# A change to a kernel

A Trainium2 kernel in raw Bass. Each change is traced through the code before it is run; then its result is given, and at the end why.

## The inputs

From the reference program:

~~~python
kernel_name = 'mk_conv_attn_hybrid_d4_conv_nchw1024_r2_6c6211'
~~~

The reference program's inputs, by name, type and shape:

~~~text
x: float32 [1, 512, 32, 32]
L0_conv_log_A: float32 [32]
L0_conv_dt_w: float32 [1, 32]
L0_conv_dt_b: float32 [1]
L0_conv_ln_w: float32 [32, 32]
L0_conv_ln_b: float32 [32, 32]
L1_conv_log_A: float32 [32]
L1_conv_w_dt: float32 [1, 32]
L1_conv_b_dt: float32 [1]
L2_attn_ln_w: float32 [2, 512]
L2_attn_ln_b: float32 [2, 512]
L2_attn_in_proj_w: float32 [2, 2144, 512]
L2_attn_conv_w: float32 [2, 1088, 4]
L2_attn_conv_b: float32 [2, 1088]
L2_attn_dt_bias: float32 [2, 32]
L2_attn_A_log: float32 [2, 32]
L2_attn_D: float32 [2, 32]
L2_attn_rms_w: float32 [2, 1024]
L2_attn_out_proj_w: float32 [2, 512, 1024]
L2_ffn_weight: float32 [512, 512]
L3_attn_norm_w: float32 [512]
L3_attn_in_proj_w: float32 [2308, 512]
L3_attn_in_proj_b: float32 [2308]
L3_attn_A_log: float32 [4]
L3_attn_D: float32 [4]
L3_attn_dt_bias: float32 [4]
L3_attn_out_proj_w: float32 [512, 1024]
L3_attn_out_proj_b: float32 [512]
L3_ffn_gate_w: float32 [8, 512]
L3_ffn_w1: float32 [8, 512, 2048]
L3_ffn_b1: float32 [8, 2048]
L3_ffn_w2: float32 [8, 2048, 512]
L3_ffn_b2: float32 [8, 512]
~~~

## The kernel

This version passes the check below. Parts that the changes do not touch are left out, as marked.

~~~python
from contextlib import ExitStack
import numpy as np
import concourse.bass as bass
from concourse import mybir
P = 128
F32 = mybir.dt.float32
F16 = mybir.dt.float16
U32 = mybir.dt.uint32
ACT = mybir.ActivationFunctionType
ALU = mybir.AluOpType
AX = mybir.AxisListType
ds = bass.ds
SEQ, SIDE = 512, 32
TOK = SIDE * SIDE
TT = TOK // P
D = 512
KD = D // P
GROUPS = 32
DI = 1024
JD = DI // P
NS = 32
H2 = 32
LAYERS = 2
TAPS = 4
# ... lines 25 to 30 stand in the diff
        self.nc, self.ctx, self.ins, self.out = nc, ctx, ins, out
        self.stage_end = self.sem("stage_end")
        self.stage_sems = None
        self.t = self.sb("t_res", [P, TT, D])
        self.stats = self.sb("t_stats", [P, TT, 6])
        self.ident = self.sb("ident", [P, P])
        self.tri = self.sb("tri", [P, P])
        self.after = self.sb("after", [P, P])
        self.after16 = self.sb("after16", [P, P], F16)
        self.tri16 = self.sb("tri16", [P, P], F16)
        self.ones = self.sb("ones", [P, P])
        self.sel16 = self.sb("sel16", [H2, JD, P], F16)
# ... lines 43 to 47 left out
    def sb(self, name, shape, dt=F32, ctx=None):
        return (ctx or self.ctx).enter_context(self.nc.sbuf_tensor(name, shape, dt))
    def sem(self, name, ctx=None):
        return (ctx or self.ctx).enter_context(self.nc.semaphore(name))
    def stage_sem(self, name, used):
        used.append(self.sem(name, self.stage_sems))
# ... lines 54 to 59 left out
    def zero_tables(self, e, zero):
        e.memset(zero[:], 0.0).then_inc(self.zero_set, 1)
        e.wait_ge(self.zero_set, 1)
        e.dma_start(self.xs_dram[0:FILLED * P, :].rearrange("(b p) f -> p b f", p=P),
                    zero[:].unsqueeze(1).to_broadcast([P, FILLED, D])).then_inc(self.zero_out, 16)
        e.dma_start(self.ys_dram[TOPK * TT * P:(FILLED - 2) * P, :].rearrange("(b p) f -> p b f", p=P),
                    zero[:].unsqueeze(1).to_broadcast([P, FILLED - 2 - TOPK * TT, D])).then_inc(self.zero_out, 16)
    def apart(self, e):
        e.sem_inc(self.passed, 1)
# ... lines 69 to 77 left out
def stage_l01(core, ps):
    nc, ins, t = core.nc, core.ins, core.t
    cx = ExitStack()
    sb = lambda n, s, d=F32: core.sb(n, s, d, cx)
# ... lines 82 to 108 left out
    dec_hi, dec_lo = sb("dec_hi01", [H2, D], F16), sb("dec_lo01", [H2, D], F16)
# ... lines 110 to 115 left out
    par_in = sem("par01_in")
    dve_own = sem("dve_own01")
    act_own = sem("act_own01")
# ... lines 119 to 145 left out
    def sp(e):
        for j in range(KD):
            e.dma_start(xcm[:, j, :], ins["x_cm"][j * P:(j + 1) * P, :]).then_inc(x_cm_in, 16)
        for dst, name in ((selT, "c_selT"), (g16, "c_g16"), (onesn, "c_onesn"), (lnw, "ln2d_w"), (lnb, "ln2d_b"),
                          (dtw, "dt_w01"), (dtb, "dt_b01"), (loga, "log_A01")):
            e.dma_start(dst[:], ins[name]).then_inc(par_in, 16)
        core.load_consts(e)
        e.dma_start(t[:], ins["x_tm"].rearrange("(i p) f -> p i f", p=P)).then_inc(x_tm_in, 16)
    def dve(e):
        own = Chain(e, dve_own)
# ... lines 156 to 176 left out
        own(e.scalar_tensor_tensor(out=sh[:], in0=mv[:, :, 0], scalar=-1.0, in1=rc[:], op0=ALU.mult, op1=ALU.mult))
        for j in range(KD):
            e.tensor_scalar(xcm[:, j, :], xcm[:, j, :], rc[:, j:j + 1], sh[:, j:j + 1], ALU.mult, ALU.add).then_inc(x_hat, 1)
        e.wait_ge(par_in, PAR)
# ... lines 181 to 188 left out
        for i in range(TT):
            e.tensor_tensor(grp(xn[:, i, :]), grp(t[:, i, :]), per_group(mg), ALU.subtract).then_inc(centred, 1)
# ... lines 191 to 202 left out
    def scans(e, l):
# ... lines 204 to 208 left out
        e.tensor_tensor(dec_lo[:], dec[:], dec_hi[:], ALU.subtract).then_inc(dec_low, 1)
# ... lines 210 to 226 left out
    def act(e):
        own = Chain(e, act_own)
# ... lines 229 to 231 left out
        e.wait_ge(par_in, PAR)
# ... lines 233 to 256 left out
    def pe(e):
        e.wait_ge(par_in, PAR)
# ... lines 259 to 296 left out
MB_DPROJ = 2 * DI + 2 * NS + H2
# ... lines 298 to 303 left out
def stage_mamba(core, ps):
    nc, ins, t = core.nc, core.ins, core.t
    cx = ExitStack()
    sb = lambda n, s, d=F32: core.sb("mb_" + n, s, d, cx)
# ... lines 308 to 315 left out
    raw = [ring[:, b * MB_DPROJ:(b + 1) * MB_DPROJ] for b in range(2)]
# ... lines 317 to 327 left out
    E = sb("E", [P, MB_ER * 512])
# ... lines 329 to 338 left out
    S = sb("S", [NS, DI])
# ... lines 340 to 345 left out
    dve_own, act_own, pool_own = sem("dve_own"), sem("act_own"), sem("pool_own")
    layer_open = sem("layer_open")
    ring_free = sem("ring_free")
    par_in = sem("par_in")
    raw_in = [sem(f"raw_in{b}") for b in range(2)]
    w_hi, w_lo = sem("w_hi"), sem("w_lo")
    var_done, sd_done = sem("var_done"), sem("sd_done")
    un_done, turned, uf_done, uhi_done, ulo_done = (sem(n) for n in ("un_done", "turned", "uf_done", "uhi_done", "ulo_done"))
# ... lines 354 to 382 left out
    def sp(e):
        e.dma_start(kept, t[:]).then_inc(t_kept, 16)
        with e.Fori(0, LAYERS) as l:
            e.wait_ge(ring_free, l + 1)
            for n in range(MB_PIECES):
                if n == 2:
                    e.wait_ge(layer_open, l + 1)
                    e.dma_start(par[:], ins["m_par"][l, :, :]).then_inc(par_in, 16)
                if n >= 2:
                    e.wait_ge(w_hi, l * MB_PIECES + n - 1)
                    e.wait_ge(w_lo, l * MB_PIECES + n - 1)
                if n < KD:
                    e.dma_start(raw[n % 2], W_IN[l, n * P:(n + 1) * P, :]).then_inc(raw_in[n % 2], 16)
# ... lines 396 to 401 left out
    def dve(e):
        own = Chain(e, dve_own)
        def aggregate():
# ... lines 405 to 407 left out
            e.tensor_scalar(rstd[:], mv[:, :, 1], MB_EPS, None, ALU.add).then_inc(var_done, 1)
        def lower(l, n):
            e.wait_ge(w_hi, l * MB_PIECES + (n + 1))
            if n < KD:
                e.tensor_tensor(wi_lo[:, n, :], raw[n % 2], wi_hi[:, n, :], ALU.subtract).then_inc(w_lo, 1)
            else:
                for q in range(4):
                    j = 4 * (n - KD) + q
                    x = e.scalar_tensor_tensor(out=wo_lo[:, j, :], in0=raw[n % 2][:, q * D:(q + 1) * D],
                                               scalar=par[:, MB_RMSW + j:MB_RMSW + j + 1], in1=wo_hi[:, j, :],
                                               op0=ALU.mult, op1=ALU.subtract)
                x.then_inc(w_lo, 1)
        def split_u(l, i):
# ... lines 421 to 426 left out
            e.tensor_tensor(u_lo[:, :, i * P:(i + 1) * P], v, hi, ALU.subtract).then_inc(ulo_done, 1)
# ... lines 428 to 432 left out
        e.wait_ge(sd_done, 1)
# ... lines 434 to 441 left out
        e.tensor_scalar(rstd[:], mv[:, :, 1], MB_EPS, None, ALU.add).then_inc(var_done, 1)
        e.wait_ge(var_done, 2)
        e.tensor_copy(rv[:], mv[:, 0, 0:1]).then_inc(layer_open, 1)
        start = own.n
        with e.Fori(0, LAYERS) as l:
# ... lines 447 to 449 left out
            e.wait_ge(sd_done, l + 2)
            own(e.reciprocal(rstd[:], rstd[:]))
            for i in range(TT):
                e.tensor_scalar(un[:, i, :], h[:, i, :], mv[:, i, 0:1], rstd[:, i:i + 1], ALU.subtract, ALU.mult)\
                    .then_inc(un_done, 1)
            lower(l, 0)
            lower(l, 1)
            e.wait_ge(par_in, (l + 1) * 16)
# ... lines 458 to 473 left out
            e.tensor_tensor(la[:], dt[:], nega[:].unsqueeze(1).to_broadcast([P, TT, H2]), ALU.mult).then_inc(la_done, 1)
            e.wait_ge(la_done, l + 1)
            own(e.tensor_copy(la_hi[:], la[:]))
            e.tensor_tensor(la_lo[:], la[:], la_hi[:], ALU.subtract).then_inc(split_la, 1)
# ... lines 478 to 515 left out
            def lower_y(g):
                e.wait_ge(yhi_done, g + 1)
                e.tensor_tensor(y_lo[:], y, y_hi[:], ALU.subtract).then_inc(ylo_done, 1)
# ... lines 519 to 599 left out
    def act(e):
        own = Chain(e, act_own)
        def upper(l, n):
            e.wait_ge(raw_in[n % 2], l * (MB_PIECES // 2 * 16) + (n // 2 + 1) * 16)
            if n < KD:
                e.activation(wi_hi[:, n, :], raw[n % 2], ACT.Copy).then_inc(w_hi, 1)
            else:
                for q in range(4):
                    j = 4 * (n - KD) + q
                    x = e.activation(wo_hi[:, j, :], raw[n % 2][:, q * D:(q + 1) * D], ACT.Copy,
                                     scale=par[:, MB_RMSW + j:MB_RMSW + j + 1])
                x.then_inc(w_hi, 1)
# ... lines 612 to 917 left out
def stage_ffn(core, ps):
    nc, ins, t = core.nc, core.ins, core.t
    cx = ExitStack()
    sb = lambda n, s, d=F32: core.sb("f_" + n, s, d, cx)
# ... lines 922 to 934 left out
    amax, tscale, inv, mult = (sb(n, [P, TT]) for n in ("amax", "tscale", "inv", "mult"))
# ... lines 936 to 940 left out
    dve_own = sem("dve_own")
    var_done, sd_done, magic_set = sem("var_done"), sem("sd_done"), sem("magic_set")
    tern_done, wsc_done = sem("tern_done"), sem("wsc_done")
    w_tr, w_ev, wsc_mm = sem("w_tr"), sem("w_ev"), sem("wsc_mm")
    un_done, turned, hi_done, lo_done = (sem(n) for n in ("un_done", "turned", "hi_done", "lo_done"))
    h_mm, qa_done, q_done, q_tr, q_ev, o_mm, o_done, t_done = (
        sem(n) for n in ("h_mm", "qa_done", "q_done", "q_tr", "q_ev", "o_mm", "o_done", "t_done"))
# ... lines 948 to 955 left out
    def dve(e):
        own = Chain(e, dve_own)
# ... lines 958 to 960 left out
        e.tensor_scalar(rstd[:], mv[:, :, 1], 1e-5, None, ALU.add).then_inc(var_done, 1)
# ... lines 962 to 966 left out
        e.wait_ge(sd_done, 1)
        own(e.reciprocal(rstd[:], rstd[:]))
        def weights(j):
            e.tensor_scalar(diag[:, j, :], core.ident[:], scale[:, j:j + 1], None, ALU.mult)
            own(e.tensor_scalar(low[:, j, :], wn[:, j, :], nhalf[:, j:j + 1], None, ALU.is_lt))
            e.scalar_tensor_tensor(out=tern[:, j, :], in0=wn[:, j, :], scalar=half[:, j:j + 1], in1=low[:, j, :],
                                   op0=ALU.is_gt, op1=ALU.subtract).then_inc(tern_done, 1)
        def normalise(i):
            if i >= 2:
                e.wait_ge(turned, i - 1)
            e.tensor_scalar(un[:, i % 2, :], t[:, i, :], mv[:, i, 0:1], rstd[:, i:i + 1], ALU.subtract, ALU.mult)\
                .then_inc(un_done, 1)
# ... lines 979 to 981 left out
        def low_part(i):
# ... lines 983 to 985 left out
            e.tensor_tensor(u_lo[:, i % 2, :], ps[:, i % 2, :], u_hi[:, i % 2, :], ALU.subtract).then_inc(lo_done, 1)
# ... lines 987 to 1000 left out
        def update(i):
# ... lines 1002 to 1004 left out
            if i >= 2:
                e.wait_ge(t_done, i - 1)
            e.scalar_tensor_tensor(out=upd[:, i % 2, :], in0=ps[:, 6 + i % 2, :], scalar=tscale[:, i:i + 1],
                                   in1=wscale[:], op0=ALU.mult, op1=ALU.mult).then_inc(o_done, 1)
        def statistics(i):
            e.wait_ge(t_done, i + 1)
            e.bn_stats(core.stats[:, i, :], t[:, i, :])
        rounds((0, normalise), (1, low_part), (2, quantise), (3, update), (4, statistics))
    def act(e):
        e.wait_ge(var_done, 1)
        e.activation(rstd[:], rstd[:], ACT.Sqrt).then_inc(sd_done, 1)
# ... lines 1016 to 1033 left out
    def pool(e):
        e.memset(minus_magic[:], -FF_MAGIC).then_inc(magic_set, 1)
        for i in range(TT):
            e.wait_ge(o_done, i + 1)
            e.tensor_tensor(t[:, i, :], t[:, i, :], upd[:, i % 2, :], ALU.add).then_inc(t_done, 1)
    def pe(e):
        def turn(i):
            e.wait_ge(un_done, i + 1)
# ... lines 1042 to 1088 left out
AT_DPROJ = 2 * DI + AT_HN + 2 * AT_HN * NS
AT_CX, AT_CDT, AT_CBC = DI, 2 * DI, 2 * DI + AT_HN
AT_PIECES = 6
AT_RAWS = 4
def stage_l3(core, ps):
    nc, ins, t = core.nc, core.ins, core.t
    cx = ExitStack()
    sb = lambda n, s, d=F32: core.sb("ab_" + n, s, d, cx)
# ... lines 1097 to 1101 left out
    raw = [sb(f"raw{b}", [P, AT_DPROJ]) for b in range(AT_RAWS)]
# ... lines 1103 to 1115 left out
    E, gm, M = sb("E", [P, AT_HN, P]), sb("gm", [P, AT_HN, P]), sb("M", [P, AT_HN, P])
    xs, xdt, xe, dx = (sb(n, [P, DI]) for n in ("xs", "xdt", "xe", "dx"))
    zt, th, sz, y1, y = (sb(n, [P, DI]) for n in ("zt", "th", "sz", "y1", "y"))
    S = sb("S", [NS, DI])
    yT_hi, yT_lo = sb("yT_hi", [P, DI], F16), sb("yT_lo", [P, DI], F16)
    dve_own, act_own = sem("dve_own"), sem("act_own")
    par_in, rstd_done = sem("par_in"), sem("rstd_done")
# ... lines 1123 to 1132 left out
     xe_done, dx_done, y2_done, y3_done, y_done, yt_mm, yhi_done, ylo_done, out_mm, t_done) = (s[n] for n in names)
# ... lines 1134 to 1145 left out
    def sp_ahead(e):
        e.dma_start(nw[:], ins["a_nw"]).then_inc(nw_in, 16)
        for n in range(KD):
            e.dma_start(raw[n][:], ins["a_in_w"][n * P:(n + 1) * P, :]).then_inc(raw_in[n], 16)
    def sp(e):
        for dst, name in zip((inb, outb, alog, dpar, dtb), PARS):
            e.dma_start(dst[:], ins[name].partition_broadcast(P)).then_inc(par_in, 16)
        for n in range(KD, AT_PIECES):
            e.wait_ge(w_hi, n - AT_RAWS + 1)
            e.wait_ge(w_lo, n - AT_RAWS + 1)
# ... lines 1156 to 1158 left out
        e.wait_ge(w_hi, AT_PIECES)
        e.wait_ge(w_lo, AT_PIECES)
    PAR = 16 * len(PARS)
    def dve(e):
        own = Chain(e, dve_own)
# ... lines 1164 to 1166 left out
        e.tensor_scalar(rstd[:], mv[:, :, 1], AT_LN_EPS, None, ALU.add).then_inc(var_done, 1)
        e.wait_ge(sd_done, 1)
# ... lines 1169 to 1171 left out
        e.tensor_scalar(r2[:], v2[:], AT_RMS_EPS, None, ALU.add).then_inc(var_done, 1)
        e.wait_ge(sd_done, 2)
# ... lines 1174 to 1182 left out
        e.wait_ge(par_in, PAR)
# ... lines 1184 to 1190 left out
        own(e.scalar_tensor_tensor(out=dt[:], in0=dtx[:], scalar=0.0, in1=dtl[:], op0=ALU.max, op1=ALU.add))
        e.wait_ge(nega_done, 1)
        e.tensor_tensor(la[:], dt[:], nega[:].unsqueeze(1).to_broadcast([P, TT, AT_HN]), ALU.mult).then_inc(la_done, 1)
# ... lines 1194 to 1225 left out
        def statistics(i, g):
            e.wait_ge(t_done, g + 1)
            core.apart(e)
            e.bn_stats(core.stats[:, i, :], t[:, i, :])
        def body(i, first, last):
            g = i
            e.wait_ge(g_mm, g + 1)
            e.tensor_tensor(gm[:], ps[:, 6, :].rearrange("p (h t) -> p h t", h=AT_HN),
                            core.tri[:].unsqueeze(1).to_broadcast([P, AT_HN, P]), ALU.mult).then_inc(gm_done, 1)
# ... lines 1235 to 1252 left out
            e.tensor_tensor(yT_lo[:], two(2, 4), yT_hi[:], ALU.subtract).then_inc(ylo_done, 1)
# ... lines 1254 to 1264 left out
            e.scalar_tensor_tensor(out=t[:, i, :], in0=ps[:, 0, :], scalar=0.5, in1=t[:, i, :], op0=ALU.mult,
                                   op1=ALU.add).then_inc(t_done, 1)
# ... lines 1267 to 1269 left out
    def upper(e, n):
        e.wait_ge(raw_in[n % AT_RAWS], (n // AT_RAWS + 1) * 16)
        if n < KD:
            e.activation(wi_hi[:, n, :], raw[n % AT_RAWS][:], ACT.Copy, scale=nw[:, n:n + 1]).then_inc(w_hi, 1)
        else:
            j = 4 * (n - KD)
            e.activation(wo_hi[:, j:j + 4, :], raw[n % AT_RAWS][:, 0:4 * D].rearrange("p (j f) -> p j f", j=4), ACT.Copy)\
                .then_inc(w_hi, 1)
    def lower(e, n):
        e.wait_ge(w_hi, n + 1)
        if n < KD:
            e.scalar_tensor_tensor(out=wi_lo[:, n, :], in0=raw[n % AT_RAWS][:], scalar=nw[:, n:n + 1], in1=wi_hi[:, n, :],
                                   op0=ALU.mult, op1=ALU.subtract).then_inc(w_lo, 1)
        else:
            j = 4 * (n - KD)
            e.tensor_tensor(wo_lo[:, j:j + 4, :], raw[n % AT_RAWS][:, 0:4 * D].rearrange("p (j f) -> p j f", j=4),
                            wo_hi[:, j:j + 4, :], ALU.subtract).then_inc(w_lo, 1)
    def low_part(e, i):
        e.wait_ge(hi_done, i + 1)
        e.tensor_tensor(u_lo[:, :, i * P:(i + 1) * P], ps[:, i % 4, :].rearrange("p (k c) -> p k c", k=KD),
                        u_hi[:, :, i * P:(i + 1) * P], ALU.subtract).then_inc(lo_done, 1)
    def act(e):
        own = Chain(e, act_own)
        e.wait_ge(nw_in, 16)
        e.wait_ge(var_done, 1)
        e.activation(rstd[:], rstd[:], ACT.Sqrt).then_inc(sd_done, 1)
        e.wait_ge(var_done, 2)
        e.activation(r2[:], r2[:], ACT.Sqrt).then_inc(sd_done, 1)
        upper(e, 0)
        e.wait_ge(rstd_done, 1)
        def normalise(i):
            if i >= 2:
                e.wait_ge(turned, i - 1)
            e.activation(un[:, i % 2, :], t[:, i, :], ACT.Identity, bias=shift[:, i:i + 1], scale=rstd[:, i:i + 1])\
                .then_inc(un_done, 1)
# ... lines 1305 to 1315 left out
        e.wait_ge(par_in, PAR)
# ... lines 1317 to 1342 left out
    def pool(e):
        e.memset(S[:], 0.0).then_inc(zeroed, 1)
        e.wait_ge(zeroed, 1)
        e.wait_ge(un_done, TT)
        e.wait_ge(par_in, PAR)
        e.tensor_tensor(t[:], t[:], outb[:].unsqueeze(1).to_broadcast([P, TT, D]), ALU.add).then_inc(bias_added, 1)
# ... lines 1349 to 1363 left out
    def pe(e):
        for i in range(TT):
            e.wait_ge(un_done, i + 1)
# ... lines 1367 to 1371 left out
        e.wait_ge(w_lo, KD)
# ... lines 1373 to 1379 left out
        def project(i, out, col, width):
            for k in range(KD):
                for m, (a, b) in enumerate(((u_hi, wi_hi), (u_hi, wi_lo), (u_lo, wi_hi))):
                    x = e.matmul(out, a[:, k, ds(i * P, P)], b[:, k, col:col + width],
# ... lines 1384 to 1403 left out
        def body(i, first, last):
            g = i
            e.wait_ge(bc_done, g + 1)
            if first:
# ... lines 1408 to 1438 left out
            if not last:
# ... lines 1440 to 1447 left out
            if not last:
                project_z(i + 1, 1)
            e.wait_ge(ylo_done, g + 1)
            if not first:
                e.wait_ge(t_done, g)
# ... lines 1453 to 1457 left out
            if not last:
# ... lines 1459 to 1461 left out
EX_F = 2048
EX_FB = EX_F // P
EX_GB = 4
EX_FG = EX_FB // EX_GB
EX_PIECES = 8
EX_MAGIC = 1.5 * 2.0 ** 23
EX_LN_EPS = 1e-5
# ... lines 1469 to 1491 stand in the diff
    topi, topf = sb("topi", [P, TT, E], U32), sb("topf", [P, TT, E])
# ... lines 1493 to 1534 stand in the diff
        body(E - 2, 0, False)
        body(E - 1, 1, True)
    def load(e, m, q):
        e.dma_start(raw[q], ins["e_w"][ds(m * P, P), :]).then_inc(raw_in[q], 16)
    def sp_ahead(e):
        for m in range(2):
            load(e, m, m)
    def sp(e):
        for dst, name in PARS:
            e.dma_start(dst[:], ins[name]).then_inc(par_in, 16)
        for m in range(2, EX_PIECES):
            e.wait_ge(wlo_done, m - 1)
            load(e, m, m % 2)
        for q in range(EX_RAWS):
            if q < 2:
                e.wait_ge(wlo_done, EX_PIECES - 1 + q)
            if q == 0:
                e.wait_ge(scattered, 16 * TT * TOPK)
                e.wait_ge(xg_in, 16)
            load(e, EX_PIECES + q, q)
        with e.Fori(EX_PIECES // EX_RAWS + 1, E * EX_PIECES // EX_RAWS) as i:
            for q in range(EX_RAWS):
                e.wait_ge(wlo_done, i * EX_RAWS + (q - EX_RAWS + 1))
                load(e, i * EX_RAWS + q, q)
        for i in range(TT):
            e.wait_ge(t_done, TOPK * (i + 1))
            e.dma_start(core.out[i * P:(i + 1) * P, :], t[:, i, :]).then_inc(out_sent, 16)
        e.wait_ge(out_sent, 16 * TT)
    def dve(e):
        own = Chain(e, dve_own)
        e.sem_inc(hlo_done, HLO0)
        e.sem_inc(y_ev, YEV0)
# ... lines 1567 to 1569 left out
        e.tensor_scalar(rstd[:], mv[:, :, 1], EX_LN_EPS, None, ALU.add).then_inc(var_done, 1)
        e.wait_ge(sd_done, 1)
        own(e.reciprocal(rstd[:], rstd[:]))
        for i in range(TT):
            e.tensor_scalar(un[:, i, :], t[:, i, :], mv[:, i, 0:1], rstd[:, i:i + 1], ALU.subtract, ALU.mult)\
                .then_inc(un_done, 1)
        for n in range(len(EX_FIRST_AT)):
            lower(e, 0, 0, n, n % 2)
        wide = lambda x: x.unsqueeze(2).to_broadcast([P, TT, E])
        e.wait_ge(logits, 1)
        own(e.tensor_copy(lg[:], ps[:, 7, 0:TT * E].rearrange("p (i x) -> p i x", i=TT)))
        own(e.tensor_reduce(red[:], lg[:], AX.X, ALU.max))
        e.tensor_tensor(lg[:], lg[:], wide(red[:]), ALU.subtract).then_inc(max_done, 1)
        e.wait_ge(exp_done, 1)
        own(e.tensor_reduce(inv[:], pr[:], AX.X, ALU.add))
        own(e.reciprocal(inv[:], inv[:]))
        own(e.tensor_tensor(pr[:], pr[:], wide(inv[:]), ALU.mult))
        for i in range(TT):
            x = e.max(top[:, i, :], pr[:, i, :])
        own(x)
        for i in range(TT):
            x = e.max_index(topi[:, i, :], top[:, i, :], pr[:, i, :])
        own(x)
# ... lines 1593 to 1599 stand in the diff
        e.wait_ge(ranks, 1)
        own(e.tensor_copy(tot[:], ps[:, 6, 0:TT * E].rearrange("p (i x) -> p i x", i=TT)))
        for i in range(TT):
            own(e.tensor_tensor(before[:, i + 1, :], before[:, i, :], tot[:, i, :], ALU.add))
        own(e.tensor_scalar(nb[:], before[:, TT, :], 1.0 / P, 0.5 - 0.5 / P, ALU.mult, ALU.add))
        own(e.tensor_scalar(nb[:], nb[:], EX_MAGIC, None, ALU.add))
# ... lines 1606 to 1614 stand in the diff
        own(e.tensor_tensor(pos[:], pos[:], first_slot[:].unsqueeze(1).to_broadcast([P, TT, E]), ALU.add))
        for k in range(TOPK):
            own(e.tensor_tensor(pk[:], pick[k][:], pos[:], ALU.mult))
# ... lines 1618 to 1623 stand in the diff
        def add_bias(tiles):
            for i in tiles:
                e.wait_ge(b2_mm, i + 1)
                e.tensor_tensor(t[:, i, :], t[:, i, :], ps[:, i % 4, :], ALU.add).then_inc(b2_done, 1)
        for n in range(len(EX_FIRST_AT), EX_MIX_AT):
            lower(e, 0, 0, n, n % 2)
        add_bias(range(TT // 2))
        lower(e, 0, 0, EX_PIECES - 2, 0)
        add_bias(range(TT // 2, TT - 1))
        lower(e, 0, 0, EX_PIECES - 1, 1)
        add_bias((TT - 1,))
        e.wait_ge(b2_done, TT)
        e.sem_inc(h_taken, H_TAKEN0)
        lower_x(e, 0)
        def bias(x, s, j):
            e.wait_ge(h_mm, s * EX_FG + (j + 1))
            e.wait_ge(hlo_done, s * EX_FG + (j + 1))
            e.tensor_tensor(hb[:, j % 2, :].rearrange("p (c n) -> p c n", c=EX_GB),
                            ps[:, j, :].rearrange("p (c n) -> p c n", c=EX_GB),
                            b1[:, ds(x, 1), j * EX_GB:(j + 1) * EX_GB].rearrange("p o c -> p (o c)").unsqueeze(2)
                            .to_broadcast([P, EX_GB, P]), ALU.add).then_inc(h_taken, 1)
# ... lines 1645 to 1662 stand in the diff
            if k:
                e.wait_ge(t_done, n)
            e.scalar_tensor_tensor(out=t[:, i, :], in0=un[:, n % TT, :], scalar=top[:, i, k:k + 1], in1=t[:, i, :],
# ... lines 1666 to 1676 stand in the diff
            .then_inc(xlo_done, 1)
    def upper_x(e, s):
        e.wait_ge(turned, s + 1)
        e.copy(x_hi[:], ps[:, 4, :].rearrange("p (k n) -> p k n", k=KD)).then_inc(xhi_done, 1)
    def act(e):
# ... lines 1682 to 1688 stand in the diff
            e.wait_ge(turned0, i + 1)
            e.copy(hb[:, i % 2, :], ps[:, i % 2, :]).then_inc(copied0, 1)
            if i in EX_FIRST_AT:
                first_upper(EX_FIRST_AT.index(i))
        e.wait_ge(max_done, 1)
        e.activation(pr[:], lg[:], ACT.Exp).then_inc(exp_done, 1)
        for n in range(len(EX_FIRST_AT), EX_PIECES):
            if n == EX_MIX_AT:
                e.wait_ge(mix_turned, 1)
# ... lines 1698 to 1705 stand in the diff
                    e.wait_ge(y_mm, s + YMM0)
                e.activation(hb[:, j % 2, :], hb[:, j % 2, :], ACT.Silu).then_inc(silu_done, 1)
# ... lines 1708 to 1714 stand in the diff
                e.wait_ge(un_done, i + 1)
                if i >= 2:
                    e.wait_ge(copied0, i - 1)
                for k in range(KD):
                    x = e.transpose(ps[:, i % 2, k * P:(k + 1) * P], un[:, i, k * P:(k + 1) * P], core.ident[:])
                x.then_inc(turned0, 1)
            if i == 1:
                e.wait_ge(par_in, PAR)
            if i >= 1:
                e.wait_ge(copied0, i)
# ... lines 1725 to 1727 left out
        x.then_inc(logits, 1)
        e.wait_ge(mask_done, 1)
        m2 = mask[:].rearrange("p i x -> p (i x)")
        e.matmul(ps[:, 7, TT * E:2 * TT * E], core.tri[:], m2, start=True, stop=True)
        e.matmul(ps[:, 6, 0:TT * E], core.ones[:], m2, start=True, stop=True).then_inc(ranks, 1)
        e.wait_ge(mix_done, 1)
        for i in range(TT):
            x = e.transpose(ps[0:E, 6 + i // 4, (i % 4) * P:(i % 4 + 1) * P], mask[:, i, :], core.ident[:])
        x.then_inc(mix_turned, 1)
        e.wait_ge(mix_ev, 1)
        for i in range(TT):
            if i >= 4:
                e.wait_ge(b2_done, i - 3)
# ... lines 1741 to 1747 stand in the diff
            for k in range(KD):
# ... lines 1749 to 1756 stand in the diff
                e.wait_ge(h_taken, s * EX_FG + (j + 1))
                for c in range(EX_GB):
# ... lines 1759 to 1765 stand in the diff
            e.wait_ge(wlo_done, x * EX_PIECES + EX_PIECES)
            for j in range(EX_FG):
                e.wait_ge(hlo_done, s * EX_FG + (j + 1 + HLO0))
                if j == 0:
# ... lines 1770 to 1779 stand in the diff
        for i in range(TT):
            for k in range(TOPK):
                e.indirect_dma_start(out=xs_dram, out_offset=bass.IndirectOffsetOnAxis(ap=slot[:, k, i:i + 1], axis=0),
                                     in_=un[:, i, :], in_offset=None).then_inc(scattered, 16)
        e.wait_ge(scattered, 16 * TT * TOPK)
        def fetch(s):
            e.dma_start(xg[:], xs_dram[ds(s * P, P), :]).then_inc(xg_in, 16)
        fetch(0)
# ... lines 1788 to 1794 stand in the diff
            e.wait_ge(y_ev, s + 1 + YEV0)
            core.apart(e)
# ... lines 1797 to 1804 stand in the diff
        core.apart(e)
        for n in range(TOPK * TT):
            i, k = n // TOPK, n % TOPK
            if n >= TT:
                e.wait_ge(t_done, n - TT + 1)
            e.indirect_dma_start(out=un[:, n % TT, :], out_offset=None, in_=ys_dram[0:(FILLED - 2) * P, :],
# ... lines 1811 to 1813 left out
def program(nc, ins, out):
    with ExitStack() as ctx:
        core = Core(nc, ctx, ins, out)
        ps = ctx.enter_context(nc.psum_tensor("banks", [P, 8, 512], F32))
        stages = []
        before = ctx.enter_context(ExitStack())
        for make in (stage_l01, stage_mamba, stage_ffn, stage_l3, stage_moe):
# ... lines 1821 to 1825 left out
            stages.append(stage)
# ... lines 1827 to 1831 left out
        block = ctx.enter_context(nc.Block())
        @block.sync
        def _(sp):
            for k, stage in enumerate(stages):
# ... lines 1836 to 1839 left out
                sp.sem_inc(core.stage_end, 1)
        @block.scalar
        def _(act):
            for k, stage in enumerate(stages):
                open_stage(act, k)
                stage["act"](act)
                act.drain().then_inc(core.stage_end, 1)
        @block.vector
        def _(dve):
            for k, stage in enumerate(stages):
                open_stage(dve, k)
                stage["dve"](dve)
                dve.drain().then_inc(core.stage_end, 1)
        @block.gpsimd
        def _(pool):
            for k, stage in enumerate(stages):
# ... lines 1856 to 1861 left out
                pool.drain().then_inc(core.stage_end, 1)
        @block.tensor
        def _(pe):
            for k, stage in enumerate(stages):
                open_stage(pe, k)
                stage["pe"](pe)
                pe.drain().then_inc(core.stage_end, 1)
def shape_constants():
    k = np.arange(P)
    c = {"c_ident": np.eye(P, dtype=np.float32),
         "c_tri": (k[:, None] <= k[None, :]).astype(np.float32),
         "c_after": (k[:, None] > k[None, :]).astype(np.float32)}
    c["c_tri16"] = c["c_tri"].astype(np.float16)
    c["c_after16"] = c["c_after"].astype(np.float16)
    c["c_ones"] = np.ones((P, P), np.float32)
    r, j, p = np.arange(H2)[:, None, None], np.arange(JD)[None, :, None], k[None, None, :]
    c["c_sel16"] = (r == 4 * j + p // 32).astype(np.float16)
    c["c_selT"] = (np.arange(H2)[None, None, :] == 4 * j + k[:, None, None] // 32).astype(np.float32)
    per_group = SEQ // GROUPS
    c["c_g16"] = ((k[:, None] // per_group == k[None, :] // per_group) / per_group).astype(np.float32)
    c["c_onesn"] = np.full((P, P), 1 / (per_group * TOK), np.float32)
    signs = np.ones((1, 1))
# ... lines 1884 to 1890 stand in the diff
    columns = lambda a: a.reshape(LAYERS, -1, P).transpose(0, 2, 1)
    par = np.zeros((LAYERS, P, MB_NPAR), np.float32)
    conv_w, conv_b = i["L2_attn_conv_w"], i["L2_attn_conv_b"]
    par[:, :, MB_LNW:MB_LNW + KD] = columns(i["L2_attn_ln_w"])
    par[:, :, MB_LNB:MB_LNB + KD] = columns(i["L2_attn_ln_b"])
    par[:, :, MB_CVW:MB_CVB] = conv_w[:, :DI].reshape(LAYERS, JD, P, TAPS).transpose(0, 2, 1, 3).reshape(LAYERS, P, -1)
# ... lines 1897 to 1899 left out
    par[:, :, MB_DCOL:MB_RMSW] = columns(np.repeat(i["L2_attn_D"], DI // H2, axis=1))
# ... lines 1901 to 1903 left out
    w1 = i["L3_ffn_w1"].reshape(E, KD, P, EX_F)
    w2 = i["L3_ffn_w2"].reshape(E, EX_FG, EX_GB, P, D).transpose(0, 1, 3, 2, 4).reshape(E, EX_FG, P, EX_F)
    return {
        "x_cm": x, "x_tm": x.T,
        "ln2d_w": i["L0_conv_ln_w"].reshape(TT, P).T, "ln2d_b": i["L0_conv_ln_b"].reshape(TT, P).T,
        "dt_w01": np.stack([np.tile(i["L0_conv_dt_w"][0], 4), np.tile(i["L1_conv_w_dt"][0], 4)], 1),
        "dt_b01": np.stack([np.tile(i["L0_conv_dt_b"], SIDE), np.tile(i["L1_conv_b_dt"], SIDE)], 1),
        "log_A01": np.stack([i["L0_conv_log_A"], i["L1_conv_log_A"]], 1),
# ... lines 1912 to 1919 left out
        "e_w": np.concatenate([w1, w2], 1).reshape(-1, EX_F)}
def kernel(**inputs):
    import concourse.bacc as bacc
    from concourse.bass_utils import run_bass_kernel_spmd
    arrays = {**shape_constants(), **laid_out({k: np.asarray(v) for k, v in inputs.items()})}
    arrays = {k: np.ascontiguousarray(v) for k, v in arrays.items()}
    nc = bacc.Bacc("TRN2", target_bir_lowering=False, num_devices=1)
    ins = {k: nc.dram_tensor(k, v.shape, mybir.dt.from_np(v.dtype), kind="ExternalInput").ap() for k, v in arrays.items()}
# ... lines 1928 to 1930 left out
    return np.ascontiguousarray(np.asarray(result).T).reshape(1, SEQ, SIDE, SIDE)
~~~

## The check

Each version is built for the chip and then run in the instruction-level simulator with its race detector on. The run must end, and the outputs must be finite and agree with the reference within bounds. A version can fail by a data race, a semaphore race, a deadlock, NaN or inf, wrong values, a read of memory that it has not written, or a refusal by the build. The simulator fills memory that was never written with NaN and refuses most reads of bytes that still belong to an earlier tile.

## Change 1, to the kernel above

~~~diff
--- before.py
+++ after.py
@@ -25,6 +25,8 @@
 E, TOPK = 8, 2
 BLOCKS = TOK // P
 FILLED = TOPK * TT + E + 1
+MOST = FILLED - 2
+LEAST = TOPK * TT
 TABLE = FILLED + BLOCKS
 class Core:
     def __init__(self, nc, ctx, ins, out):
@@ -1469,23 +1471,25 @@
 EX_FIRST_AT = (1, 2, 5, 6)
 EX_MIX_AT = 6
 EX_RAWS = 4
+PLAN_OWNER = 2 * E + 1
+PLAN_SIDE = PLAN_OWNER + MOST
 def stage_moe(core, ps):
     nc, ins, t = core.nc, core.ins, core.t
     cx = ExitStack()
     sb = lambda n, s, d=F32: core.sb("eb_" + n, s, d, cx)
     used = []
     sem = lambda n: core.stage_sem("e_" + n, used)
-    w_hi, w_lo = [sb("w_hi0", [P, EX_PIECES, EX_F], F16)], [sb("w_lo0", [P, EX_PIECES, EX_F], F16)]
+    w_hi = sb("w_hi", [P, 2, EX_PIECES, EX_F], F16)
     raw = [sb(f"raw{b}", [P, EX_F])[:] for b in range(2)]
     un = sb("un", [P, TT, D])
     room = un[:].rearrange("p i f -> p (i f)")
     raw += [room[:, b * EX_F:(b + 1) * EX_F] for b in range(2)]
-    w_hi.append(sb("w_hi1", [P, EX_PIECES, EX_F], F16))
-    w_lo.append(sb("w_lo1", [P, EX_PIECES, EX_F], F16))
+    w_lo = sb("w_lo", [P, 2, EX_PIECES, EX_F], F16)
     gw = sb("gw", [P, KD, E])
     b1, b2 = sb("b1", [P, E, EX_FB]), sb("b2", [E, D])
-    iota = sb("iota", [P, E])
+    iota = sb("iota", [P, 2 * E + MOST])
     mv, rstd = sb("mv", [P, TT, 2]), sb("rstd", [P, TT])
+    reached, owner = sb("reached", [P, MOST, E]), sb("owner", [P, 2, MOST])
     lg, pr, top, pos, pk = (sb(n, [P, TT, E]) for n in ("lg", "pr", "top", "pos", "pk"))
     pick = [sb(f"pick{k}", [P, TT, E]) for k in range(TOPK)]
     mask, tot = sb("mask", [P, TT, E]), sb("tot", [P, TT, E])
@@ -1493,42 +1497,46 @@
     red, inv = sb("red", [P, TT]), sb("inv", [P, TT])
     before = sb("before", [P, TT + 1, E])
     nb, cum, first, first_slot = (sb(n, [P, E]) for n in ("nb", "cum", "first", "first_slot"))
-    plan = sb("plan", [P, 2 * E + 1], U32)
+    plan = sb("plan", [P, PLAN_SIDE + MOST], U32)
     slotf, slot = sb("slotf", [P, TOPK, TT]), sb("slot", [P, TOPK, TT], U32)
     xg, x_hi, x_lo = sb("xg", [P, D]), sb("x_hi", [P, KD, P], F16), sb("x_lo", [P, KD, P], F16)
     hb = sb("hb", [P, 2, EX_GB * P])
     h_hi, h_lo = sb("h_hi", [P, EX_FG, EX_GB * P], F16), sb("h_lo", [P, EX_FG, EX_GB * P], F16)
     y = sb("y", [P, D])
     xs_dram, ys_dram = core.xs_dram, core.ys_dram
-    names = """par_in var_done sd_done un_done turned0 copied0 logits max_done exp_done mask_done ranks table_done
+    names = """par_in var_done sd_done un_done turned0 copied0 logits max_done exp_done mask_done ranks table_done plan_done
          scattered xg_in turned xhi_done xlo_done whi_done wlo_done h_mm h_taken silu_done hhi_done
-        hlo_done y_mm y_ev y_out expert_done t_done y_sent out_sent mix_done mix_turned mix_ev b2_mm b2_done dve_own act_own""".split()
+        hlo_done y_mm y_ev y_out t_done y_sent out_sent mix_done mix_turned mix_ev b2_mm b2_done dve_own act_own""".split()
     s_ = {n: sem(n) for n in names}
-    (par_in, var_done, sd_done, un_done, turned0, copied0, logits, max_done, exp_done, mask_done, ranks, table_done,
+    (par_in, var_done, sd_done, un_done, turned0, copied0, logits, max_done, exp_done, mask_done, ranks, table_done, plan_done,
      scattered, xg_in, turned, xhi_done, xlo_done, whi_done, wlo_done, h_mm, h_taken, silu_done,
-     hhi_done, hlo_done, y_mm, y_ev, y_out, expert_done, t_done, y_sent, out_sent, mix_done, mix_turned, mix_ev, b2_mm, b2_done, dve_own, act_own) = \
+     hhi_done, hlo_done, y_mm, y_ev, y_out, t_done, y_sent, out_sent, mix_done, mix_turned, mix_ev, b2_mm, b2_done, dve_own, act_own) = \
         (s_[n] for n in names)
     raw_in = [core.sem(f"e_raw_in{b}") for b in range(EX_RAWS)]
     back = [sem(f"back{b}") for b in range(TT)]
     PARS = ((gw, "e_gw"), (b1, "e_b1"), (b2, "e_b2"), (iota, "c_iota"))
     PAR = 16 * len(PARS)
-    H_TAKEN0, HLO0, YMM0, YEV0, YSENT0, EXPERT0 = EX_FG, 2, 1, 1, 1, 1
-    def experts(e, piece, block, end):
+    H_TAKEN0, HLO0, YMM0, YEV0, YSENT0 = EX_FG, 2, 1, 1, 1
+    def blocks(e, block):
+        total = e.value_load(plan[0:1, 2 * E:2 * E + 1], min_val=LEAST, max_val=MOST)
+        with e.Fori(0, LEAST) as s:
+            block(s)
+        with e.Fori(LEAST, MOST) as s:
+            with e.If(s < total):
+                block(s)
+    def experts(e, pieces, block):
         def body(x, side, last):
             count = e.value_load(plan[0:1, ds(x, 1)], min_val=0, max_val=BLOCKS)
-            start = e.value_load(plan[0:1, ds(x + E, 1)], min_val=0, max_val=FILLED - 2)
+            start = e.value_load(plan[0:1, ds(x + E, 1)], min_val=0, max_val=MOST)
             with e.Fori(0, EX_PIECES // EX_RAWS) as i:
-                for q in range(2):
-                    if piece and not last:
-                        for n in (2 * q, 2 * q + 1):
-                            piece(x + 1, 1 - side, i * EX_RAWS + n, n, x * (EX_PIECES // EX_RAWS) + i)
-                    with e.If(i * 2 + q < count):
-                        block(x, side, start + (i * 2 + q))
-            with e.Fori(EX_PIECES // 2, BLOCKS) as b:
+                with e.If(i < count):
+                    block(x, start + i, lambda: None if last else pieces(x + 1, 1 - side, i, start))
+                with e.Else():
+                    if not last:
+                        pieces(x + 1, 1 - side, i, start)
+            with e.Fori(EX_PIECES // EX_RAWS, BLOCKS) as b:
                 with e.If(b < count):
-                    block(x, side, start + b)
-            if end:
-                end(x)
+                    block(x, start + b, lambda: None)
         with e.Fori(0, E // 2 - 1) as i:
             body(i * 2, 0, False)
             body(i * 2 + 1, 1, False)
@@ -1593,7 +1601,7 @@
         own(e.tensor_copy(topf[:], topi[:]))
         e.wait_ge(par_in, PAR)
         for k in range(TOPK):
-            x = e.tensor_tensor(pick[k][:], iota[:].unsqueeze(1).to_broadcast([P, TT, E]), wide(topf[:, :, k]), ALU.is_equal)
+            x = e.tensor_tensor(pick[k][:], iota[:, 0:E].unsqueeze(1).to_broadcast([P, TT, E]), wide(topf[:, :, k]), ALU.is_equal)
         own(x)
         e.tensor_tensor(mask[:], pick[0][:], pick[1][:], ALU.add).then_inc(mask_done, 1)
         own(e.memset(before[:, 0, :], 0.0))
@@ -1606,9 +1614,6 @@
         own(e.tensor_scalar(nb[:], nb[:], EX_MAGIC, None, ALU.subtract))
         own(e.tensor_tensor_scan(cum[:], core.ones[:, 0:E], nb[:], 0.0, ALU.mult, ALU.add))
         own(e.tensor_tensor(first[:], cum[:], nb[:], ALU.subtract))
-        e.tensor_copy(plan[:, 0:E], nb[:])
-        e.tensor_copy(plan[:, E:2 * E], first[:])
-        own(e.tensor_copy(plan[:, 2 * E:], cum[:, E - 1:E]))
         own(e.tensor_scalar(first_slot[:], first[:], float(P), None, ALU.mult))
         own(e.tensor_tensor(pos[:], ps[:, 7, TT * E:2 * TT * E].rearrange("p (i x) -> p i x", i=TT), mask[:], ALU.subtract))
         own(e.tensor_tensor(pos[:], pos[:], before[:, 0:TT, :], ALU.add))
@@ -1618,6 +1623,16 @@
             own(e.tensor_reduce(slotf[:, k, :], pk[:], AX.X, ALU.add))
         e.tensor_copy(slot[:], slotf[:]).then_inc(table_done, 1)
         e.wait_ge(table_done, 1)
+        e.tensor_copy(plan[:, 0:E], nb[:])
+        e.tensor_copy(plan[:, E:2 * E], first[:])
+        e.tensor_copy(plan[:, 2 * E:2 * E + 1], cum[:, E - 1:E])
+        own(e.tensor_tensor(reached[:], cum[:].unsqueeze(1).to_broadcast([P, MOST, E]),
+                            iota[:, 2 * E:].unsqueeze(2).to_broadcast([P, MOST, E]), ALU.is_le))
+        own(e.tensor_reduce(owner[:, 0, :], reached[:], AX.X, ALU.add))
+        own(e.tensor_tensor(reached[:], reached[:], iota[:, E:2 * E].unsqueeze(1).to_broadcast([P, MOST, E]), ALU.mult))
+        own(e.tensor_reduce(owner[:, 1, :], reached[:], AX.X, ALU.add))
+        e.tensor_scalar(plan[:, PLAN_OWNER:PLAN_SIDE], owner[:, 0, :], float(E - 1), None, ALU.min)
+        e.tensor_copy(plan[:, PLAN_SIDE:], owner[:, 1, :]).then_inc(plan_done, 1)
         e.tensor_tensor(pick[0][:], pick[0][:], wide(top[:, :, 0]), ALU.mult)
         own(e.tensor_tensor(pick[1][:], pick[1][:], wide(top[:, :, 1]), ALU.mult))
         e.tensor_tensor(mask[:], pick[0][:], pick[1][:], ALU.add).then_inc(mix_done, 1)
@@ -1645,18 +1660,23 @@
         def low(s, j):
             e.wait_ge(hhi_done, s * EX_FG + (j + 1))
             e.tensor_tensor(h_lo[:, j, :], hb[:, j % 2, :], h_hi[:, j, :], ALU.subtract).then_inc(hlo_done, 1)
-        def block(x, side, s):
+        def block(x, s, pieces):
             for j in range(EX_FG):
                 bias(x, s, j)
                 if j:
                     low(s, j - 1)
             low(s, EX_FG - 1)
             lower_x(e, s + 1)
+            pieces()
             e.wait_ge(y_mm, s + 1 + YMM0)
             e.wait_ge(y_sent, s + YSENT0)
             core.apart(e)
             e.tensor_copy(y[:], ps[:, 5, :]).then_inc(y_ev, 1)
-        experts(e, lambda x, side, n, q, m: lower(e, x, side, n, q), block, None)
+        def pieces(x, side, i, start):
+            for q in range(EX_RAWS):
+                lower(e, x, side, i * EX_RAWS + q, q)
+        e.wait_ge(plan_done, 1)
+        experts(e, pieces, block)
         for n in range(TOPK * TT):
             i, k = n // TOPK, n % TOPK
             e.wait_ge(back[n % TT], 16 * (n // TT + 1))
@@ -1666,11 +1686,10 @@
                                    op0=ALU.mult, op1=ALU.add).then_inc(t_done, 1)
     def lower(e, x, side, n, q):
         e.wait_ge(whi_done, x * EX_PIECES + (n + 1))
-        e.tensor_tensor(w_lo[side][:, n, :], raw[q], w_hi[side][:, n, :], ALU.subtract).then_inc(wlo_done, 1)
-    def upper(e, x, side, n, q, m):
+        e.tensor_tensor(w_lo[:, side, n, :], raw[q], w_hi[:, side, n, :], ALU.subtract).then_inc(wlo_done, 1)
+    def upper(e, side, n, q, m):
         e.wait_ge(raw_in[q], (m + 1 + (EX_PIECES // 2 if q < 2 else 0)) * 16)
-        e.wait_ge(expert_done, x)
-        e.copy(w_hi[side][:, n, :], raw[q]).then_inc(whi_done, 1)
+        e.copy(w_hi[:, side, n, :], raw[q]).then_inc(whi_done, 1)
     def lower_x(e, s):
         e.wait_ge(xhi_done, s + 1)
         e.tensor_tensor(x_lo[:], ps[:, 4, :].rearrange("p (k n) -> p k n", k=KD), x_hi[:], ALU.subtract)\
@@ -1682,7 +1701,7 @@
         own = Chain(e, act_own)
         def first_upper(n):
             e.wait_ge(raw_in[n % 2], 16 * (n // 2 + 1))
-            e.copy(w_hi[0][:, n, :], raw[n % 2]).then_inc(whi_done, 1)
+            e.copy(w_hi[:, 0, n, :], raw[n % 2]).then_inc(whi_done, 1)
         e.wait_ge(var_done, 1)
         e.activation(rstd[:], rstd[:], ACT.Sqrt).then_inc(sd_done, 1)
         for i in range(TT):
@@ -1698,8 +1717,8 @@
                 e.copy(hb[0:E, :, :], ps[0:E, 6:8, :]).then_inc(mix_ev, 1)
             first_upper(n)
         upper_x(e, 0)
-        e.wait_ge(table_done, 1)
-        def block(x, side, s):
+        e.wait_ge(plan_done, 1)
+        def block(x, s, pieces):
             for j in range(EX_FG):
                 e.wait_ge(h_taken, s * EX_FG + (j + 1 + H_TAKEN0))
                 if j == 0:
@@ -1708,7 +1727,12 @@
                 e.wait_ge(silu_done, s * EX_FG + (j + 1))
                 e.copy(h_hi[:, j, :], hb[:, j % 2, :]).then_inc(hhi_done, 1)
             upper_x(e, s + 1)
-        experts(e, lambda x, side, n, q, m: upper(e, x, side, n, q, m), block, None)
+            pieces()
+        def pieces(x, side, i, start):
+            e.wait_ge(y_mm, start + YMM0)
+            for q in range(EX_RAWS):
+                upper(e, side, i * EX_RAWS + q, q, (x - 1) * (EX_PIECES // EX_RAWS) + i)
+        experts(e, pieces, block)
     def pe(e):
         for i in range(TT + 1):
             if i < TT:
@@ -1741,7 +1765,6 @@
             e.matmul(ps[:, i % 4, :], hb[0:E, i // 4, (i % 4) * P:(i % 4 + 1) * P], b2[:], start=True, stop=True)\
                 .then_inc(b2_mm, 1)
         e.sem_inc(y_mm, YMM0)
-        e.sem_inc(expert_done, EXPERT0)
         def turn(s):
             e.wait_ge(xg_in, s * 16 + 16)
             core.apart(e)
@@ -1749,8 +1772,10 @@
                 x = e.transpose(ps[:, 4, k * P:(k + 1) * P], xg[:, k * P:(k + 1) * P], core.ident[:])
             x.then_inc(turned, 1)
         turn(0)
-        e.wait_ge(table_done, 1)
-        def block(x, side, s):
+        e.wait_ge(plan_done, 1)
+        def block(s):
+            x = e.value_load(plan[0:1, ds(s + PLAN_OWNER, 1)], min_val=0, max_val=E - 1)
+            side = e.value_load(plan[0:1, ds(s + PLAN_SIDE, 1)], min_val=0, max_val=1)
             e.wait_ge(wlo_done, x * EX_PIECES + KD)
             e.wait_ge(xlo_done, s + 1)
             for j in range(EX_FG):
@@ -1759,7 +1784,8 @@
                     f = j * EX_GB + c
                     for k in range(KD):
                         for m, (a, b) in enumerate(((w_hi, x_hi), (w_hi, x_lo), (w_lo, x_hi))):
-                            o = e.matmul(ps[:, j, c * P:(c + 1) * P], a[side][:, k, f * P:(f + 1) * P], b[:, k, :],
+                            o = e.matmul(ps[:, j, c * P:(c + 1) * P],
+                                         a[:, ds(side, 1), k, f * P:(f + 1) * P].rearrange("p o c -> p (o c)"), b[:, k, :],
                                          start=(k == 0 and m == 0), stop=(k == KD - 1 and m == 2))
                 o.then_inc(h_mm, 1)
             turn(s + 1)
@@ -1770,10 +1796,11 @@
                     e.wait_ge(y_ev, s + YEV0)
                 for c in range(EX_GB):
                     for m, (a, b) in enumerate(((h_hi, w_hi), (h_hi, w_lo), (h_lo, w_hi))):
-                        o = e.matmul(ps[:, 5, :], a[:, j, c * P:(c + 1) * P], b[side][:, KD + j, c * D:(c + 1) * D],
+                        o = e.matmul(ps[:, 5, :], a[:, j, c * P:(c + 1) * P],
+                                     b[:, ds(side, 1), KD + j, c * D:(c + 1) * D].rearrange("p o c -> p (o c)"),
                                      start=(j == 0 and c == 0 and m == 0), stop=(j == EX_FG - 1 and c == EX_GB - 1 and m == 2))
             o.then_inc(y_mm, 1)
-        experts(e, None, block, lambda x: e.drain().then_inc(expert_done, 1))
+        blocks(e, block)
     def pool(e):
         e.wait_ge(un_done, TT)
         e.wait_ge(table_done, 1)
@@ -1788,7 +1815,7 @@
         e.wait_ge(turned, 1)
         fetch(1)
         e.sem_inc(y_sent, YSENT0)
-        def block(x, side, s):
+        def block(s):
             e.wait_ge(turned, s + 2)
             core.apart(e)
             fetch(s + 2)
@@ -1797,8 +1824,9 @@
             e.dma_start(ys_dram[ds(s * P, P), :], y[:]).then_inc(y_out, 16)
             e.wait_ge(y_out, s * 16 + 16)
             e.sem_inc(y_sent, 1)
-        experts(e, None, block, None)
-        total = e.value_load(plan[0:1, 2 * E:2 * E + 1], min_val=TOPK * TT, max_val=FILLED - 2)
+        e.wait_ge(plan_done, 1)
+        blocks(e, block)
+        total = e.value_load(plan[0:1, 2 * E:2 * E + 1], min_val=LEAST, max_val=MOST)
         e.wait_ge(y_out, total * 16)
         e.wait_ge(xg_in, total * 16 + 32)
         e.wait_ge(wlo_done, E * EX_PIECES)
@@ -1884,7 +1912,7 @@
     while signs.shape[0] < D:
         signs = np.block([[signs, signs], [signs, -signs]])
     c["c_had"] = signs.astype(np.float16)
-    c["c_iota"] = np.tile(np.arange(E, dtype=np.float32), (P, 1))
+    c["c_iota"] = np.tile(np.concatenate([np.arange(E), 1 - 2 * (np.arange(E) % 2), np.arange(MOST)]).astype(np.float32), (P, 1))
     return c
 def laid_out(i):
     x = i["x"].reshape(SEQ, TOK)
~~~

### Trace

1. Hunks, in the diff's order.
 - Constants: `MOST = FILLED - 2`, `LEAST`, `PLAN_OWNER`, `PLAN_SIDE`. With TT=8, E=8, TOPK=2: FILLED=25, MOST=23, LEAST=16, PLAN_OWNER=17, PLAN_SIDE=40.
 - Buffers: `w_hi` and `w_lo` each merge two sides; `iota` grows; `reached` and `owner` are new; `plan` becomes [P,63].
 - Semaphores: `plan_done` is added, `expert_done` removed.
 - `blocks` is new (PE and Pool, by block number); `experts` is rewritten (DVE and ACT), with an Else.
 - DVE: plan writes move after `table_done`, with owner and side tables added; `block` calls `pieces()`.
 - `lower`/`upper` index the side axis; ACT pieces wait on `y_mm`.
 - PE: owner and side loaded per block; matmul operands take `ds(side, 1)`; the drain on `expert_done` goes.
 - Pool uses `blocks`; `c_iota` gets 39 columns.

2. Placement. `raw` and `room` are loaded ahead while the previous stage runs, so does their place move? Before: w_hi0 and w_lo0, 32 KiB each, preceded `raw`. Now `w_hi` is 2·8·2048·2 = 65536 bytes before `raw`. The offset is the same, and `w_lo` takes the 65536 after `un`. No shift.

3. Space, in bytes per partition.
 - Weights 131072, raw 16384, un 16384: 163840.
 - gw 128, b1 512, b2 2048, iota 156, mv 64, rstd 32, reached 736, owner 184: 3860.
 - lg..pk 1280, pick 512, mask/tot 512, topi/topf 512, red/inv 64, before 288, nb..first_slot 128, plan 252, slotf/slot 128: 3676.
 - xg 2048, x_hi/x_lo 2048, hb 4096, h_hi/h_lo 8192, y 2048: 18432.
 - Stage: 189808. Printed core tensors: t 16384 plus 192+512·4+256·2+2048 = 4800, so 21184.
 - Sum 210992 against about 208 KiB, the usable figure the Trainium skill's SBUF page gives. About 1,800 remain. Growth is 124+736+184+184 = 1228. Core lines 43 to 47 are left out, so the total is not complete, but the printed sum fits.

4. The table. `reached[s][x] = cum[x] <= s`; its sum over x is the number of experts that end at or before s, which is the owner of block s. With nb = 2,0,3,...: cum = 2,2,5. s=1 gives 0; s=2 gives 2 (the empty expert is skipped); s=4 gives 2. Side: signs are +1,-1,...; reached is a prefix since cum is monotone, so the sum is owner mod 2, e.g. owner 2 gives 0, owner 3 gives 1. That matches `body(i * 2, 0...)`, `body(i * 2 + 1, 1...)`. For s ≥ total the owner is 8, clamped to 7, and is not used. Totals: 2048 rows make at least 16 blocks, and at most 16+7=23, matching `min_val=LEAST, max_val=MOST`. The host row is 8+8+23=39 columns, the shape of `iota`.

5. Could plan be read before it is written? Three copies write columns 0..16, the `tensor_scalar` 17..39, the last copy 40..62 with `plan_done`. The PSUM page of the Trainium skill calls the VectorE queue strict FIFO, and `own(...)` calls after the first three copies separate them further. `owner[:, 0, :]` and `reached` are each produced under `own`. The in-place multiply of `reached` follows the own'd reduce. ACT, PE, Pool and DVE each wait `plan_done` before `value_load`. `iota` is covered by `e.wait_ge(par_in, PAR)` earlier on DVE. Pool's scatter still waits `table_done`, which follows `slot`. Plan is never rewritten.

6. Removing `expert_done`: can ACT overwrite weights that PE still reads? In expert x, pieces for x+1 go to the side of x-1. The wait is `e.wait_ge(y_mm, start + YMM0)`; `start` is the first block of x. PE adds one by `sem_inc`, then one per block on its last matmul; value start+1 means blocks 0..start-1 are complete, and all blocks of x-1 are below start. The TensorE page says MATMULs complete in program order, so the last one's increment covers the block. x=0: start 0, value 1 passes; side 1 has no readers. Middle, x=3 with start 7: y_mm ≥ 8, blocks 0..6 done. `lower` on DVE waits `whi_done`, after ACT's wait, so `w_lo` is covered in turn.

7. An empty expert 0: in x=1 start is 0, and expert 2's pieces overwrite side 0. Could DVE still be reading `w_hi` there for expert 0? Piece n of expert 2 has number 16+n; its load waited `wlo_done` at 16+n-3, at least 13, beyond expert 0's 8. Closed.

8. raw counts. The caller passes x+1 and `upper` gets `(x - 1) * 2 + i`, so m equals old `x * 2 + i`. First: x_cur=0, i=0, q=0: wait (0+1+4)·16=80, after four first-expert loads of slot 0 plus one. q=2: 16. Last: x_cur=6, i=1: m=13, 14 groups = 56 pieces, plus 8 = 64, the final `E * EX_PIECES`. SP's wait for group i is at most piece i·4, all in the group before.

9. Deadlock: DVE now does `pieces()` between `lower_x` and the `y_mm` wait; can that starve PE? At block s=start, DVE lower waits for ACT upper, which follows ACT's silus and `upper_x(s+1)`. That needs `turned` s+2, PE's `turn(s + 1)`, which comes before PE's second half. xg for s+1 was fetched in Pool block s-1, whose start needs y_ev of block s-2, already issued by DVE. ACT's y_mm wait is for block start-1, whose inputs both engines finished before. The loads need only the previous group's lowers, and those of pieces 8 to 11 also `scattered` and `xg_in`, which Pool's work ahead of its blocks brings. PE's second half waits `wlo_done` x·8+8, filled during x-1. At x=0 that is 8, before experts. No cycle. For every expert but the last: with count 0 both engines take the Else and run four pieces; with count 1, i=0 takes block and i=1 Else, so pieces are run exactly twice per expert. Counts above 2 run b=2..7 with the empty lambda.

10. Pool and PE loops: s runs 0..15, then 16..22 guarded by `s < total`, the same sequence of blocks as the old per-expert loops. PE's `y_ev` s+1, `xlo_done` s+1, `h_taken` and Pool's `turned` s+2 depend on s alone. The last fetch is total+1 ≤ 24, inside 25 blocks. Pool's closing waits keep their values. `y_mm` and `plan_done` each have one incrementing engine.

11. Operands. `a[:, ds(side, 1), k, ...]` is [P,1,128], flattened to [P,128]; partitions stay in dim 0, and the step is along the row. Register-offset stationary operands are already used in `a[:, k, ds(i * P, P)]`; a moving one appears in no printed line before the change. Offset side·16384 elements stays in the 65536-byte row and even-aligned. The broadcast inputs of `reached` are three-dimensional, like `wide`. `reached`·sign values and the u32 conversions are small exact integers.

12. `with e.Else():` and `ALU.is_le` are new names whose definitions are not printed. An Else directly after its If is the documented form in the layer above; whether the engine object carries it cannot be settled here, so a small build risk remains.

13. Weighing. Values, counts and ordering trace through. The riskiest new access is ACT's overwrite of `w_hi[:, side, ...]` without `expert_done`; it is closed by `e.wait_ge(y_mm, start + YMM0)`. The residual risk is a build refusal over space or a new name. The forecast is a pass.

Verdict before the run: it passes the check (chance of passing: 80 in 100).

### Result

The version passed the check. It also gave the right result on a Trainium2 chip.

## Why change 1 passed

A near version failed with a data race:

~~~text
RaceCondition: Single-core race (core 0)
WRITE(ab_xs) without proper synchronization with prior op WRITE(eb_raw0) that updates e_raw_in0 to 16, but this WRITE only waited on e_raw_in0 >= 0 since its last clear or decrement (2 increments before that are not counted). The prior op is SDMA packets on HWDGE queue of SP (qSPDynamicHW) engines 0,1,2,3,4,5,6,7,8,9,10,11,12,13,14,15 (#50 on engine 0).
Prior Instruction I-166 :  SP DMACopy wait:S[a_w_lo]>=6 out=[dt.float32@eb_raw0_set:[[2048, 128], [1, 2048]]] in=[dt.float32@e_w_set:[[2048, 128], [1, 2048]]] queue=qSPDynamicHW mode=Copy oob_is_err=True cce_op=AluOpType.bypass single_packet=False ant_dge_precooked=True  update:S[e_raw_in0]+=16
[cut]
~~~

From that version to this one:

~~~diff
--- before.py
+++ after.py
@@ -1480,9 +1480,10 @@
     used = []
     sem = lambda n: core.stage_sem("e_" + n, used)
-    w_hi, w_lo = sb("w_hi", [P, 2, EX_PIECES, EX_F], F16), sb("w_lo", [P, 2, EX_PIECES, EX_F], F16)
+    w_hi = sb("w_hi", [P, 2, EX_PIECES, EX_F], F16)
     raw = [sb(f"raw{b}", [P, EX_F])[:] for b in range(2)]
     un = sb("un", [P, TT, D])
     room = un[:].rearrange("p i f -> p (i f)")
     raw += [room[:, b * EX_F:(b + 1) * EX_F] for b in range(2)]
+    w_lo = sb("w_lo", [P, 2, EX_PIECES, EX_F], F16)
     gw = sb("gw", [P, KD, E])
     b1, b2 = sb("b1", [P, E, EX_FB]), sb("b2", [E, D])
~~~

The place most easily broken is where `raw` lies. `sp_ahead` loads `raw[0]` and `raw[1]` while `stage_l3` still runs. The message shows that DMA waiting for `a_w_lo` ≥ 6, and no wait on `e_raw_in0` orders the later write of `ab_xs`.

The old code put `w_hi0` and `w_lo0` first: 2 × 8·2048·2 = 65536 bytes per partition. This version puts `w_hi = sb("w_hi", [P, 2, EX_PIECES, EX_F], F16)` first, 2·8·2048·2 = 65536 bytes again, and allocates `w_lo` after `un`. So `raw`, and `un` behind it, keep their offsets, and the early load lands on the bytes it always used. Likely those are `stage_l3` weight-staging bytes dead by then; the lines deciding that are partly left out.

The near version allocated both arrays first, moving `raw` to 131072. The message names the result: WRITE(ab_xs) against the prior WRITE(eb_raw0). The rule, from the message and the code, is that a load ahead of its stage may only fill bytes the running stage has finished with.

The other risk, overwriting `w_hi` without `expert_done`, is closed by `e.wait_ge(y_mm, start + YMM0)`: at value start + 1, blocks 0 to start − 1 are complete, including all blocks of expert x − 1.

The trace in hindsight. Step 2 decided it: 65536 bytes stand before `raw` both before and after the change, the very property the near version lost. Step 13 nevertheless named the `w_hi` overwrite as riskiest; the near version's run points to placement.

One premise in step 2 is false: `room` is not loaded ahead. `sp_ahead` fills only `raw[0]` and `raw[1]`; the two halves of `room` are first loaded in `sp`, after its waits on `scattered` and `xg_in`. The slip does not touch the offset argument. The sum in step 3 recounts to 210992, leaving about 1,800 of about 212,800. Steps 3 and 11 rested in part on left-out lines: core lines 43 to 47, and whether the `i` in `ds(i * P, P)` is a register. The result settles the doubts over space, `e.Else()`, `ALU.is_le` and the register-offset moving operand: the version builds, passes, and is right on the chip.

To carry over. When a change merges or reorders buffers of a stage whose loads start during the previous stage, recompute the byte offset of each early-loaded buffer and check that it still falls on bytes the running stage has finished with.
